# A change to a kernel

A Trainium2 kernel in raw Bass. Each change is traced through the code before it is run; then its result is given, and at the end why.

## The inputs

From the reference program:

~~~python
kernel_name = 'mk_cond_resid_d2_seqx_r8_5a005d'
~~~

The reference program's inputs, by name, type and shape:

~~~text
x: float32 [16, 128, 256]
cond_2048: float32 [16, 256]
L0_cond_W_ih: float32 [256, 768]
L0_cond_W_hh: float32 [256, 768]
L0_cond_b_ih: float32 [768]
L0_cond_b_hh: float32 [768]
L1_cond_ada_w: float32 [256, 1536]
L1_cond_ada_b: float32 [1536]
L1_cond_qkv_w: float32 [256, 6144]
L1_cond_qkv_b: float32 [6144]
L1_cond_out_w: float32 [2048, 256]
L1_cond_out_b: float32 [256]
L1_cond_ffn_w1: float32 [256, 1024]
L1_cond_ffn_b1: float32 [1024]
L1_cond_ffn_w2: float32 [1024, 256]
L1_cond_ffn_b2: float32 [256]
~~~

## The kernel

This version passes the check below. Parts that the changes do not touch are left out, as marked.

~~~python
import concourse.bass as bass
from concourse import mybir
from contextlib import ExitStack
P = 128
B, T, D = 16, 128, 256
KD = D // P
GATES = 3 * D
GM = GATES // P
H, DH = 16, 128
INNER = H * DH
MLP = 4 * D
FM = MLP // P
ADA = 6 * D // P
QUAD = 4
NG = B // QUAD
N = QUAD * T
BS = 8
NBL = T // BS
GB = KD * B
assert BS * B == P
EPS = 1e-6
SCALE = DH ** -0.5
CH = 2048
EARLY = 4
BI, BH, BA, BQ = 0, GM, 2 * GM, 2 * GM + ADA
BO = BQ + 3 * H
B1 = BO + KD
B2 = B1 + FM
NB = B2 + KD
SH1, SC1, G1, SH2, SC2, G2 = (i * KD for i in range(6))
def build(nc, x, cond, W_ih, W_hh, b_ih, b_hh, ada_w, ada_b, qkv_w, qkv_b, out_w, out_b,
          f1_w, f1_b, f2_w, f2_b, out):
    f32, f16 = mybir.dt.float32, mybir.dt.float16
    ALU, ACT, AX = mybir.AluOpType, mybir.ActivationFunctionType, mybir.AxisListType
    ctx = ExitStack()
    with ctx:
        def sb(name, shape, dt=f32, scope=ctx):
            return scope.enter_context(nc.sbuf_tensor(name, shape, dt))
        def sem(name):
            return ctx.enter_context(nc.semaphore(name))
        ident = sb("ident", [P, P])
        ident16 = sb("ident16", [P, P], f16)
        w_hi = sb("w_hi", [P, 10 * CH], f16)
        w_lo = sb("w_lo", [P, 10 * CH], f16)
        bT = sb("bT", [P, NB])
        ada = sb("ada", [P, ADA, B])
        gbo = sb("gbo", [P, KD, B])
        gb2 = sb("gb2", [P, KD, B])
# ... lines 49 to 52 left out
        gru = ExitStack()
        stage = sb("stage", [P, 2, CH], f32, gru)
        wg32 = sb("wg32", [P, 2, KD, GATES], f32, gru)
        adaw = stage[:, :, :].rearrange("p s c -> p (s c)")[:, 0:KD * 6 * D].rearrange("p (k c) -> p k c", k=KD)
# ... lines 57 to 59 left out
        whh_lo = sb("whh_lo", [P, KD, GATES], f16, gru)
        wih_hi = sb("wih_hi", [P, KD, GATES], f16, gru)
        wih_lo = sb("wih_lo", [P, KD, GATES], f16, gru)
        bx32 = sb("bx32", [P, GM, P], f32, gru)
        bx_hi = sb("bx_hi", [P, GM, P], f16, gru)
        bx_lo = sb("bx_lo", [P, GM, P], f16, gru)
        bx = sb("bx", [P, GM], f32, gru)
        bn32 = sb("bn32", [P, 2, BS, KD, B], f32, gru)
        condT = sb("condT", [P, KD, B], f32, gru)
        xin = sb("xin", [P, D], f32, gru)
        x32 = sb("x32", [P, 2, KD, P], f32, gru)
        xb_hi = sb("xb_hi", [P, KD, P], f16, gru)
        xb_lo = sb("xb_lo", [P, KD, P], f16, gru)
        grz = [sb(f"grz{i}", [P, 2, BS, 2 * GB], f16, gru) for i in (0, 1)]
        gnb = [sb(f"gnb{i}", [P, 2, BS, GB, 2], f16, gru) for i in (0, 1)]
        hs = sb("hs", [P, 2, BS, GB, 2], f32, gru)
        h_hi = sb("h_hi", [P, GB, 2], f16, gru)
        h_lo = sb("h_lo", [P, GB], f16, gru)
# ... lines 78 to 82 left out
        xrb = sb("xrb", [P, KD, P], f32, gru)
# ... lines 84 to 125 left out
        bank = [ctx.enter_context(nc.psum_tensor(f"bank{i}", [P, 512], f32)) for i in range(8)]
# ... lines 127 to 134 left out
        def sems(names):
            return [sem(n) for n in names.split()]
# ... lines 137 to 141 left out
        (r_mm, hn_mm, z_mm, r_ok, z_ok, oz_ok, n_ok, npre_ok, u_ok, hhi_ok, h32_ok, hlo_ok) = sems(
            "r_mm hn_mm z_mm r_ok z_ok oz_ok n_ok npre_ok u_ok hhi_ok h32_ok hlo_ok")
        xt_T, xt_32, xt_hi, xt_lo, rz_mm, nb_mm, rz_hi, nb_hi, rz_lo, nb_lo = sems(
            "xt_T xt_32 xt_hi xt_lo rz_mm nb_mm rz_hi nb_hi rz_lo nb_lo")
        xrb_ok, xr_ok, lb_T, lb_nat, lb_st, lb_a, lb_b, lb_c, lb_r, lb_xn, lb_B, lb_m, lb_y, lb_hi, lb_lo = sems(
            "xrb_ok xr_ok lb_T lb_nat lb_st lb_a lb_b lb_c lb_r lb_xn lb_B lb_m lb_y lb_hi lb_lo")
# ... lines 148 to 162 left out
        NC = len(chunks)
        def cols(at, n):
            return slice(at, at + n) if isinstance(at, int) else bass.ds(at, n)
# ... lines 166 to 173 left out
            def load_x(n):
                for t in range(BS):
                    sp.dma_start(xin[t * B:(t + 1) * B, :], x[:, n * BS + t, :]).then_inc(x_in, 16)
# ... lines 177 to 199 left out
        def _(pool):
# ... lines 201 to 204 left out
            pool.wait_ge(ident_ok, 1)
            nc.gpsimd.tensor_copy(ident16[:, :], ident[:, :]).then_inc(const_ok, 1)
            nc.gpsimd.memset(nhalf[:, :], -0.5).then_inc(const_ok, 1)
            mul, add, sub = ALU.mult, ALU.add, ALU.subtract
            gtt, gts = nc.gpsimd.tensor_tensor, nc.gpsimd.tensor_scalar
            def x_low(n):
                pool.wait_ge(xt_hi, n + 1)
                gtt(xb_lo[:, :, :], x32[:, n % 2, :, :], xb_hi[:, :, :], sub).then_inc(xt_lo, 1)
            def keep_rows(n):
                pool.wait_ge(xrb_ok, n + 1)
                nc.gpsimd.tensor_copy(xr[:, :, :, cols(n * BS, BS)].rearrange("p k b t -> p k t b"),
                                      xrb[:, :, :].rearrange("p k (t b) -> p k t b", b=B)).then_inc(xr_ok, 1)
            def row_stats(n):
                even_mean, even_m2, odd_mean, odd_m2 = (stb[:, i:i + 1] for i in (1, 2, 4, 5))
                pool.wait_ge(lb_st, n + 1)
                gtt(lb[:, 0:1], even_mean, odd_mean, add)
                gtt(lb[:, 1:2], even_mean, odd_mean, sub)
                gtt(lb[:, 2:3], even_m2, odd_m2, add).then_inc(lb_a, 1)
                pool.wait_ge(lb_a, n + 1)
                gts(lb[:, 3:4], lb[:, 0:1], 0.5, None, mul)
                gtt(lb[:, 4:5], lb[:, 1:2], lb[:, 1:2], mul)
                gts(lb[:, 5:6], lb[:, 2:3], 1.0 / D, EPS, mul, add).then_inc(lb_b, 1)
                pool.wait_ge(lb_b, n + 1)
                gts(lb[:, 4:5], lb[:, 4:5], 0.25, None, mul).then_inc(lb_c, 1)
                pool.wait_ge(lb_c, 2 * n + 1)
                gtt(lb[:, 6:7], lb[:, 4:5], lb[:, 5:6], add).then_inc(lb_c, 1)
                pool.wait_ge(lb_c, 2 * n + 2)
                gtt(lb[:, 7:8], lb[:, 6:7], nhalf[:, 0:1], ALU.pow).then_inc(lb_r, 1)
# ... lines 233 to 238 left out
            def split_chunk(c):
                at = slice(c * CH, (c + 1) * CH)
                pool.wait_ge(stage_in[c % 2], 16 * (c // 2 + 1))
                nc.gpsimd.tensor_copy(w_hi[:, at], stage[:, c % 2, :]).then_inc(chunk_hi, 1)
                pool.wait_ge(chunk_hi, c + 1)
                gtt(w_lo[:, at], stage[:, c % 2, :], w_hi[:, at], sub).then_inc(chunk_lo, 1)
            pool.wait_ge(const_ok, 2)
            x_low(0)
            for n in range(NBL + 1):
                if n > 0:
                    keep_rows(n - 1)
                if n < NBL - 1:
                    x_low(n + 1)
                if n > 0:
                    row_stats(n - 1)
                if n < NC:
# ... lines 255 to 274 left out
        def _(pe):
            def product(ps, w, a, start, stop):
                mm = nc.tensor.matmul
                mm(ps, w[0], a[0], start=start, stop=False, skip_group_check=True)
                mm(ps, w[1], a[0], start=False, stop=False, skip_group_check=True)
                return mm(ps, w[0], a[1], start=False, stop=stop, skip_group_check=True)
            def x_block_T(n):
                pe.wait_ge(x_in, (n + 1) * (16 * BS))
                if not (isinstance(n, int) and n == 0):
                    pe.wait_ge(xt_hi, n)
                for k in range(KD):
                    mm = nc.tensor.transpose(bank[1][:, k * P:(k + 1) * P], xin[:, k * P:(k + 1) * P], ident[:, :])
                mm.then_inc(xt_T, 1)
            def x_sums(n, ps, tiles, last_read, done, part_of=None):
                at = range(len(tiles)) if part_of is None else part_of
                if at[0] == 0:
                    if not (isinstance(n, int) and n == 0):
                        pe.wait_ge(last_read, n)
                    for half, first in ((bx_hi, True), (bx_lo, False)):
                        nc.tensor.matmul(ps[:, 0:len(tiles) * P], ident16[:, :], half[:, tiles[0]:tiles[-1] + 1, :],
                                         start=first, stop=False, skip_group_check=True)
                    pe.wait_ge(xt_lo, n + 1)
                for i in at:
                    w = slice(tiles[i] * P, (tiles[i] + 1) * P)
                    for k in range(KD):
                        mm = product(ps[:, i * P:(i + 1) * P], (wih_hi[:, k, w], wih_lo[:, k, w]),
                                     (xb_hi[:, k, :], xb_lo[:, k, :]), False, k == KD - 1)
                if at[-1] == len(tiles) - 1:
                    mm.then_inc(done, 1)
            def rows_T(n):
                pe.wait_ge(xrb_ok, n + 1)
                for k in range(KD):
                    mm = nc.tensor.transpose(bank[4][:, k * P:(k + 1) * P], xrb[:, k, :], ident[:, :])
                mm.then_inc(lb_T, 1)
            def rows_back(n):
                pe.wait_ge(lb_xn, n + 1)
                for k in range(KD):
                    mm = nc.tensor.transpose(bank[5][:, k * P:(k + 1) * P], xnb[:, k * P:(k + 1) * P], ident[:, :])
                mm.then_inc(lb_B, 1)
            RZ, NN = (0, 1, 2, 3), (4, 5)
            pe.wait_ge(ident_ok, 1)
            pe.wait_ge(rows_in, 16 * 8)
            nc.tensor.transpose(bank[0][:, 0:NB], brow[:, :], ident[0:NB, 0:NB])
            for k in range(KD):
                mm = nc.tensor.transpose(bank[0][:, P + k * B:P + (k + 1) * B], crow[:, k * P:(k + 1) * P],
                                         ident[0:B, 0:B])
            mm.then_inc(small_T, 1)
            x_block_T(0)
            pe.wait_ge(adaw_in, 16)
            pe.wait_ge(cond_ok, 1)
            for m in range(ADA):
                for k in range(KD):
                    mm = nc.tensor.matmul(bank[5][:, m * B:(m + 1) * B], adaw[:, k, m * P:(m + 1) * P],
                                          condT[:, k, :], start=(k == 0), stop=(k == KD - 1))
            mm.then_inc(ada_mm, 1)
            pe.wait_ge(bx_ok, 1)
            pe.wait_ge(const_ok, 1)
            pe.wait_ge(wg_lo, 2)
            x_sums(0, bank[2], RZ, rz_lo, rz_mm)
            x_sums(0, bank[3], NN, nb_lo, nb_mm)
            pe.wait_ge(bn_ok, 2)
            rb, hb, zb = bank[0], bank[6], bank[7]
            hb2 = hb[:, 0:2 * GB].rearrange("p (j s) -> p j s", s=2)
            def gru_step(r, s):
                t1 = r * BS + (s + 1)
                if s == 0:
                    pe.wait_ge(rz_lo, r + 1)
                    pe.wait_ge(nb_lo, r + 1)
                pe.wait_ge(oz_ok, t1)
                pe.wait_ge(npre_ok, t1)
                for i in (0, 1):
                    first = i == 0
                    nc.tensor.matmul(rb[:, 0:GB], ident16[:, :], grz[i][:, r % 2, s, 0:GB], start=first, stop=False,
                                     skip_group_check=True)
                    nc.tensor.matmul(zb[:, 0:GB], ident16[:, :], grz[i][:, r % 2, s, GB:2 * GB], start=first,
                                     stop=False, skip_group_check=True)
                    nc.tensor.matmul(hb[:, 0:2 * GB], ident16[:, :], gnb[i][:, r % 2, s, :, :], start=first,
                                     stop=False, skip_group_check=True)
                pe.wait_ge(hhi_ok, t1)
                for m0, out, done in ((0, lambda m: rb[:, m * B:(m + 1) * B], r_mm),
                                      (4, lambda m: hb2[:, m * B:(m + 1) * B, 0], hn_mm),
                                      (2, lambda m: zb[:, m * B:(m + 1) * B], z_mm)):
                    for m in range(2):
                        for k in range(KD):
                            w = slice((m0 + m) * P, (m0 + m + 1) * P)
                            for half in (whh_hi, whh_lo):
                                nc.tensor.matmul(out(m), half[:, k, w], h_hi[:, k * B:(k + 1) * B, 1], start=False,
                                                 stop=False, skip_group_check=True)
                    if m0 == 0:
                        pe.wait_ge(hlo_ok, t1)
                    for m in range(2):
                        for k in range(KD):
                            w = slice((m0 + m) * P, (m0 + m + 1) * P)
                            mm = nc.tensor.matmul(out(m), whh_hi[:, k, w], h_lo[:, k * B:(k + 1) * B], start=False,
                                                  stop=True, skip_group_check=True)
                    mm.then_inc(done, 1)
            def gru_block(r, rows, ahead):
                for s in range(BS):
                    gru_step(r, s)
                    if ahead and s == 0:
                        x_block_T(r + 1)
                    if rows and s == 1:
                        rows_T(r - 1)
                    if ahead and s in (2, 3):
                        x_sums(r + 1, bank[2], RZ, rz_lo, rz_mm, (0, 1) if s == 2 else (2, 3))
                    if rows and s == 4:
                        rows_back(r - 1)
                    if ahead and s == 5:
                        x_sums(r + 1, bank[3], NN, nb_lo, nb_mm)
            gru_block(0, False, True)
            with pe.Fori(1, NBL - 1) as r:
                gru_block(r, True, True)
            gru_block(NBL - 1, True, False)
            rows_T(NBL - 1)
            rows_back(NBL - 1)
            pe.wait_ge(lb_lo, NBL)
            pe.wait_ge(chunk_lo, NC)
            def layer_norm():
                with pe.Fori(0, NG) as q:
                    for u in (0, 1):
                        pe.wait_ge(ln_nat, q * 2)
                        pe.wait_ge(ln_in, q * 2 + (u + 1))
                        for i in range(2 * KD):
                            mm = nc.tensor.transpose(bank[u][:, i * P:(i + 1) * P], tin[:, u, i // KD, i % KD, :],
                                                     ident[:, :])
                        mm.then_inc(ln_T, 1)
                with pe.Fori(0, NG) as q:
                    for u in (0, 1):
                        pe.wait_ge(ln_xn, q * 2 + (u + 1))
                        pe.wait_ge(ln_y, q * 2)
                        for i in range(2 * KD):
                            k = i % KD
                            mm = nc.tensor.transpose(bank[2 + u][:, i * P:(i + 1) * P],
                                                     xn[:, u, i // KD, k * P:(k + 1) * P], ident[:, :])
                        mm.then_inc(ln_B, 1)
# ... lines 410 to 514 left out
        @block.scalar
        def _(act):
            copy, ident_f = ACT.Copy, ACT.Identity
            def x_full(n):
                act.wait_ge(xt_T, n + 1)
                if not (isinstance(n, int) and n < 2):
                    act.wait_ge(xrb_ok, n - 1)
                nc.scalar.activation(x32[:, n % 2, :, :], bank[1][:, 0:D].rearrange("p (k c) -> p k c", k=KD),
                                     copy).then_inc(xt_32, 1)
            def x_high(n):
                nc.scalar.activation(xb_hi[:, :, :], bank[1][:, 0:D].rearrange("p (k c) -> p k c", k=KD),
                                     copy).then_inc(xt_hi, 1)
            def rz_high(n):
                act.wait_ge(rz_mm, n + 1)
                nc.scalar.activation(grz[0][:, n % 2, :, :].rearrange("p t (m b) -> p m t b", b=B),
                                     bank[2][:, :].rearrange("p (m t b) -> p m t b", m=4, b=B), copy
                                     ).then_inc(rz_hi, 1)
            def nb_high(n):
                act.wait_ge(nb_mm, n + 1)
                for m in range(KD):
                    op = nc.scalar.activation(gnb[0][:, n % 2, :, m * B:(m + 1) * B, 1],
                                              bank[3][:, m * P:(m + 1) * P].rearrange("p (t b) -> p t b", b=B), copy)
                op.then_inc(nb_hi, 1)
            def rows_full(n):
                act.wait_ge(lb_T, n + 1)
                nc.scalar.activation(natb[:, :], bank[4][:, 0:D], copy).then_inc(lb_nat, 1)
            def y_high(n):
                act.wait_ge(lb_y, n + 1)
                for k in range(KD):
                    op = nc.scalar.activation(y_hi[:, k, :, cols(n * BS, BS)].rearrange("p b t -> p t b"),
                                              yb[:, k, :].rearrange("p (t b) -> p t b", b=B), copy)
                op.then_inc(lb_hi, 1)
            act.wait_ge(gatew_in, 32)
            nc.scalar.activation(wih_hi[:, :, :], wg32[:, 0, :, :], copy).then_inc(wg_hi, 1)
            nc.scalar.activation(whh_hi[:, :, :], wg32[:, 1, :, :], copy).then_inc(wg_hi, 1)
            x_full(0)
            x_high(0)
            rz_high(0)
            act.wait_ge(bn_ok, 1)
            nb_high(0)
            act.wait_ge(zeros_ok, 1)
            nc.scalar.activation(zg[:, 0:GM], bx[:, :], ACT.Sigmoid).then_inc(oz_ok, 1)
            def gru_block(r, rows, ahead):
                for s in range(BS):
                    t1 = r * BS + (s + 1)
                    act.wait_ge(r_mm, t1)
                    nc.scalar.activation(zr[:, :, 1], bank[0][:, 0:GB], ACT.Sigmoid).then_inc(r_ok, 1)
                    act.wait_ge(z_mm, t1)
                    nc.scalar.activation(zg[:, :], bank[7][:, 0:GB], ACT.Sigmoid).then_inc(z_ok, 1)
                    nc.scalar.activation(zz[:, :, 1], bank[7][:, 0:GB], ACT.Sigmoid, scale=-1.0).then_inc(oz_ok, 1)
                    act.wait_ge(npre_ok, t1 + 1)
                    nc.scalar.activation(nu[:, :, 0], npre[:, :, 1], ACT.Tanh).then_inc(n_ok, 1)
                    if ahead and s == 0:
                        x_full(r + 1)
                    if ahead and s == 1:
                        x_high(r + 1)
                    if rows and s == 1:
                        rows_full(r - 1)
                    if ahead and s == 4:
                        rz_high(r + 1)
                    if ahead and s == 5:
                        nb_high(r + 1)
                    if rows and s == 6:
                        y_high(r - 1)
            gru_block(0, False, True)
            with act.Fori(1, NBL - 1) as r:
                gru_block(r, True, True)
            gru_block(NBL - 1, True, False)
            rows_full(NBL - 1)
            y_high(NBL - 1)
            def layer_norm():
                with act.Fori(0, NG) as q:
                    for u in (0, 1):
                        act.wait_ge(ln_T, q * 2 + (u + 1))
                        nc.scalar.activation(nat[:, cols(q * QUAD + 2 * u, 2), :],
                                             bank[u][:, :].rearrange("p (j d) -> p j d", j=2), copy
                                             ).then_inc(ln_nat, 1)
                with act.Fori(0, NG) as q:
                    for u in (0, 1):
                        act.wait_ge(ln_y, q * 2 + (u + 1))
                        nc.scalar.activation(y_hi[:, :, cols(q * QUAD + 2 * u, 2), :].rearrange("p k j t -> p j k t"),
                                             yf[:, u, :, :, :], copy).then_inc(ln_hi, 1)
# ... lines 597 to 678 left out
        def _(dve):
# ... lines 680 to 688 left out
            dve.wait_ge(small_sb, 1)
            tt(bx[:, 0:4], bT[:, BI:BI + 4], bT[:, BH:BH + 4], ALU.add).then_inc(bx_a, 1)
            copy(bx[:, 4:6], bT[:, BI + 4:BI + 6]).then_inc(bx_a, 1)
            copy(bn32[:, :, :, :, :].rearrange("p r t k b -> p (r t) k b"),
                 bT[:, BH + 4:BH + 6].unsqueeze(1).unsqueeze(3).broadcast_to([P, 2 * BS, KD, B])).then_inc(bn_a, 1)
            dve.wait_ge(bx_a, 2)
            copy(bx32[:, :, :], bx[:, :].unsqueeze(2).broadcast_to([P, GM, P])).then_inc(bx_b, 1)
            dve.wait_ge(bn_a, 1)
            bn = bn32[:, :, :, :, :].rearrange("p r t k b -> p (r t k b)")
            nb = [g[:, :, :, :, 0].rearrange("p r t j -> p (r t j)") for g in gnb]
            copy(nb[0], bn).then_inc(bn_ok, 1)
            dve.wait_ge(bx_b, 1)
            copy(bx_hi[:, :, :], bx32[:, :, :]).then_inc(bx_c, 1)
            dve.wait_ge(bn_ok, 1)
            tt(nb[1], bn, nb[0], ALU.subtract).then_inc(bn_ok, 1)
            dve.wait_ge(bx_c, 1)
            tt(bx_lo[:, :, :], bx32[:, :, :], bx_hi[:, :, :], ALU.subtract).then_inc(bx_ok, 1)
            dve.wait_ge(cond_ok, 1)
            cond_row = condT[:, :, :].rearrange("p k b -> p (k b)")
            copy(hs[:, 1, BS - 1, :, 1], cond_row).then_inc(zeros_ok, 1)
            copy(h_hi[:, :, 1], cond_row).then_inc(hhi_ok, 1)
            dve.wait_ge(hhi_ok, 1)
            tt(h_lo[:, :], cond_row, h_hi[:, :, 1], ALU.subtract).then_inc(hlo_ok, 1)
            for n, (hi, lo) in enumerate(((wih_hi, wih_lo), (whh_hi, whh_lo))):
                dve.wait_ge(wg_hi, n + 1)
                tt(lo[:, :, :], wg32[:, n, :, :], hi[:, :, :], ALU.subtract).then_inc(wg_lo, 1)
            dve.wait_ge(ada_mm, 1)
            tt(ada[:, :, :], bank[5][:, 0:ADA * B].rearrange("p (m b) -> p m b", b=B),
               bT[:, BA:BA + ADA].unsqueeze(2).broadcast_to([P, ADA, B]), ALU.add).then_inc(ada_add, 1)
            dve.wait_ge(ada_add, 1)
            for sc in (SC1, SC2):
                nc.vector.tensor_scalar_add(ada[:, sc:sc + KD, :], ada[:, sc:sc + KD, :], 1.0).then_inc(ada_ok, 1)
            for dst, gate_tile, bias in ((gbo, G1, BO), (gb2, G2, B2)):
                tt(dst[:, :, :], ada[:, gate_tile:gate_tile + KD, :],
                   bT[:, bias:bias + KD].unsqueeze(2).broadcast_to([P, KD, B]), ALU.mult).then_inc(ada_ok, 1)
            def rz_low(n):
                dve.wait_ge(rz_hi, n + 1)
                for m in range(4):
                    at = slice(m * B, (m + 1) * B)
                    op = tt(grz[1][:, n % 2, :, at], bank[2][:, m * P:(m + 1) * P].rearrange("p (t b) -> p t b", b=B),
                            grz[0][:, n % 2, :, at], ALU.subtract)
                op.then_inc(rz_lo, 1)
            def nb_low(n):
                dve.wait_ge(nb_hi, n + 1)
                for m in range(KD):
                    at = slice(m * B, (m + 1) * B)
                    op = tt(gnb[1][:, n % 2, :, at, 1], bank[3][:, m * P:(m + 1) * P].rearrange(
                        "p (t b) -> p t b", b=B), gnb[0][:, n % 2, :, at, 1], ALU.subtract)
                op.then_inc(nb_lo, 1)
            def rows_sum(n):
                dve.wait_ge(h32_ok, (n + 1) * BS)
                if not (isinstance(n, int) and n == 0):
                    dve.wait_ge(xr_ok, n)
                    dve.wait_ge(lb_T, n)
                for k in range(KD):
                    op = tt(xrb[:, k, :].rearrange("p (t b) -> p t b", b=B),
                            x32[:, n % 2, k, :].rearrange("p (t b) -> p t b", b=B),
                            hs[:, n % 2, :, k * B:(k + 1) * B, 1], ALU.add)
                op.then_inc(xrb_ok, 1)
            def rows_stats(n):
                dve.wait_ge(lb_nat, n + 1)
                nc.vector.bn_stats(stb[:, :], natb[:, :]).then_inc(lb_st, 1)
            def rows_norm(n):
                dve.wait_ge(lb_r, n + 1)
                ts(xnb[:, :], natb[:, :], lb[:, 3:4], lb[:, 7:8], ALU.subtract, ALU.mult).then_inc(lb_xn, 1)
            def modulate(dst, src, tile, op, done, n):
                tt(dst[:, :, :].rearrange("p k (t b) -> p k t b", b=B), src.rearrange("p (k t b) -> p k t b", k=KD, b=B),
                   ada[:, tile:tile + KD, :].unsqueeze(2).broadcast_to([P, KD, BS, B]), op).then_inc(done, 1)
            def rows_scale(n):
                dve.wait_ge(lb_B, n + 1)
                modulate(ym, bank[5][:, 0:D], SC1, ALU.mult, lb_m, n)
            def rows_shift(n):
                dve.wait_ge(lb_m, n + 1)
                if not (isinstance(n, int) and n == 0):
                    dve.wait_ge(lb_lo, n)
                modulate(yb, ym[:, :, :].rearrange("p k c -> p (k c)"), SH1, ALU.add, lb_y, n)
            rz_low(0)
            nb_low(0)
            dve.wait_ge(ada_ok, 4)
            def gru_block(r, rows, ahead):
                for s in range(BS):
                    t1 = r * BS + (s + 1)
                    dve.wait_ge(r_ok, t1)
                    dve.wait_ge(hn_mm, t1)
                    nc.vector.tensor_tensor_scan(npre[:, :, :].rearrange("p j s -> p (j s)"),
                                                 zr[:, :, :].rearrange("p j s -> p (j s)"), bank[6][:, 0:2 * GB], 0.0,
                                                 ALU.mult, ALU.add).then_inc(npre_ok, 1)
                    dve.wait_ge(z_ok, t1)
                    before = hs[:, (r + 1) % 2, BS - 1, :, 1] if s == 0 else hs[:, r % 2, s - 1, :, 1]
                    tt(nu[:, :, 1], zg[:, :], before, ALU.mult).then_inc(u_ok, 1)
                    dve.wait_ge(u_ok, t1)
                    dve.wait_ge(n_ok, t1)
                    gates = (zz[:, :, :].rearrange("p j s -> p (j s)"), nu[:, :, :].rearrange("p j s -> p (j s)"),
                             0.0, ALU.mult, ALU.add)
                    nc.vector.tensor_tensor_scan(h_hi[:, :, :].rearrange("p j s -> p (j s)"), *gates
                                                 ).then_inc(hhi_ok, 1)
                    nc.vector.tensor_tensor_scan(hs[:, r % 2, s, :, :].rearrange("p j s -> p (j s)"), *gates
                                                 ).then_inc(h32_ok, 1)
                    dve.wait_ge(hhi_ok, t1 + 1)
                    dve.wait_ge(h32_ok, t1)
                    tt(h_lo[:, :], hs[:, r % 2, s, :, 1], h_hi[:, :, 1], ALU.subtract).then_inc(hlo_ok, 1)
                    if rows:
                        {0: rows_sum, 1: rows_stats, 3: rows_norm, 4: rows_scale, 6: rows_shift}.get(
                            s, lambda n: None)(r - 1)
                    if ahead and s == 5:
                        rz_low(r + 1)
                    if ahead and s == 6:
                        nb_low(r + 1)
            gru_block(0, False, True)
            with dve.Fori(1, NBL - 1) as r:
                gru_block(r, True, True)
            gru_block(NBL - 1, True, False)
            for stage_of in (rows_sum, rows_stats, rows_norm, rows_scale, rows_shift):
                stage_of(NBL - 1)
            def layer_norm():
                with dve.Fori(0, NG) as q:
                    for u in (0, 1):
# ... lines 806 to 913 left out
_INS = ["x", "cond_2048", "L0_cond_W_ih", "L0_cond_W_hh", "L0_cond_b_ih", "L0_cond_b_hh", "L1_cond_ada_w",
        "L1_cond_ada_b", "L1_cond_qkv_w", "L1_cond_qkv_b", "L1_cond_out_w", "L1_cond_out_b", "L1_cond_ffn_w1",
        "L1_cond_ffn_b1", "L1_cond_ffn_w2", "L1_cond_ffn_b2"]
def kernel(**inputs):
# ... lines 918 to 922 left out
    for name in _INS:
        a = _np.ascontiguousarray(inputs[name])
        arrays[f"in_{name}"] = a
        args.append(nc.dram_tensor(f"in_{name}", a.shape, mybir.dt.from_np(a.dtype), kind="ExternalInput").ap())
    args.append(nc.dram_tensor("out", (B, T, D), mybir.dt.float32, kind="ExternalOutput").ap())
# ... lines 928 to 931 left out
~~~

## The check

Each version is built for the chip and then run in the instruction-level simulator with its race detector on. The run must end, and the outputs must be finite and agree with the reference within bounds. A version can fail by a data race, a semaphore race, a deadlock, NaN or inf, wrong values, a read of memory that it has not written, or a refusal by the build. The simulator fills memory that was never written with NaN and refuses most reads of bytes that still belong to an earlier tile.

## Change 1, to the kernel above

~~~diff
--- before.py
+++ after.py
@@ -60,9 +60,9 @@
         whh_lo = sb("whh_lo", [P, KD, GATES], f16, gru)
         wih_hi = sb("wih_hi", [P, KD, GATES], f16, gru)
         wih_lo = sb("wih_lo", [P, KD, GATES], f16, gru)
-        bx32 = sb("bx32", [P, GM, P], f32, gru)
-        bx_hi = sb("bx_hi", [P, GM, P], f16, gru)
-        bx_lo = sb("bx_lo", [P, GM, P], f16, gru)
+        bx32 = sb("bx32", [P, BS * GM * B], f32, gru)
+        bx_hi = sb("bx_hi", [P, BS * GM * B], f16, gru)
+        bx_lo = sb("bx_lo", [P, BS * GM * B], f16, gru)
         bx = sb("bx", [P, GM], f32, gru)
         bn32 = sb("bn32", [P, 2, BS, KD, B], f32, gru)
         condT = sb("condT", [P, KD, B], f32, gru)
@@ -211,7 +211,7 @@
                 pool.wait_ge(xt_hi, n + 1)
                 gtt(xb_lo[:, :, :], x32[:, n % 2, :, :], xb_hi[:, :, :], sub).then_inc(xt_lo, 1)
             def keep_rows(n):
-                pool.wait_ge(xrb_ok, n + 1)
+                pool.wait_ge(xrb_ok, KD * (n + 1))
                 nc.gpsimd.tensor_copy(xr[:, :, :, cols(n * BS, BS)].rearrange("p k b t -> p k t b"),
                                       xrb[:, :, :].rearrange("p k (t b) -> p k t b", b=B)).then_inc(xr_ok, 1)
             def row_stats(n):
@@ -245,10 +245,10 @@
             pool.wait_ge(const_ok, 2)
             x_low(0)
             for n in range(NBL + 1):
+                if n < NBL - 1:
+                    x_low(n + 1)
                 if n > 0:
                     keep_rows(n - 1)
-                if n < NBL - 1:
-                    x_low(n + 1)
                 if n > 0:
                     row_stats(n - 1)
                 if n < NC:
@@ -285,24 +285,27 @@
                 for k in range(KD):
                     mm = nc.tensor.transpose(bank[1][:, k * P:(k + 1) * P], xin[:, k * P:(k + 1) * P], ident[:, :])
                 mm.then_inc(xt_T, 1)
-            def x_sums(n, ps, tiles, last_read, done, part_of=None):
-                at = range(len(tiles)) if part_of is None else part_of
-                if at[0] == 0:
-                    if not (isinstance(n, int) and n == 0):
-                        pe.wait_ge(last_read, n)
-                    for half, first in ((bx_hi, True), (bx_lo, False)):
-                        nc.tensor.matmul(ps[:, 0:len(tiles) * P], ident16[:, :], half[:, tiles[0]:tiles[-1] + 1, :],
-                                         start=first, stop=False, skip_group_check=True)
+            def x_bias(n, rz):
+                cut = BS * 2 * GB
+                ps, at, last_read = (bank[2], slice(0, cut), rz_lo) if rz else (bank[3], slice(cut, None), nb_lo)
+                if not (isinstance(n, int) and n == 0):
+                    pe.wait_ge(last_read, 2 * n if rz else n)
+                for half, first in ((bx_hi, True), (bx_lo, False)):
+                    nc.tensor.matmul(ps[:, 0:cut if rz else cut // 2], ident16[:, :], half[:, at], start=first,
+                                     stop=False, skip_group_check=True)
+            def x_tile(n, m):
+                if m == 4:
                     pe.wait_ge(xt_lo, n + 1)
-                for i in at:
-                    w = slice(tiles[i] * P, (tiles[i] + 1) * P)
-                    for k in range(KD):
-                        mm = product(ps[:, i * P:(i + 1) * P], (wih_hi[:, k, w], wih_lo[:, k, w]),
-                                     (xb_hi[:, k, :], xb_lo[:, k, :]), False, k == KD - 1)
-                if at[-1] == len(tiles) - 1:
-                    mm.then_inc(done, 1)
+                ps, i, width = (bank[2], m, 4 * B) if m < 4 else (bank[3], m - 4, 2 * B)
+                ps = ps[:, 0:BS * width].rearrange("p (t c) -> p t c", c=width)[:, :, i * B:(i + 1) * B]
+                w = slice(m * P, (m + 1) * P)
+                for k in range(KD):
+                    mm = product(ps, (wih_hi[:, k, w], wih_lo[:, k, w]), (xb_hi[:, k, :], xb_lo[:, k, :]), False,
+                                 k == KD - 1)
+                if m in (3, 5):
+                    mm.then_inc(nb_mm if m == 5 else rz_mm, 1)
             def rows_T(n):
-                pe.wait_ge(xrb_ok, n + 1)
+                pe.wait_ge(xrb_ok, (n + 1) * KD)
                 for k in range(KD):
                     mm = nc.tensor.transpose(bank[4][:, k * P:(k + 1) * P], xrb[:, k, :], ident[:, :])
                 mm.then_inc(lb_T, 1)
@@ -311,7 +314,6 @@
                 for k in range(KD):
                     mm = nc.tensor.transpose(bank[5][:, k * P:(k + 1) * P], xnb[:, k * P:(k + 1) * P], ident[:, :])
                 mm.then_inc(lb_B, 1)
-            RZ, NN = (0, 1, 2, 3), (4, 5)
             pe.wait_ge(ident_ok, 1)
             pe.wait_ge(rows_in, 16 * 8)
             nc.tensor.transpose(bank[0][:, 0:NB], brow[:, :], ident[0:NB, 0:NB])
@@ -320,35 +322,39 @@
                                          ident[0:B, 0:B])
             mm.then_inc(small_T, 1)
             x_block_T(0)
-            pe.wait_ge(adaw_in, 16)
-            pe.wait_ge(cond_ok, 1)
-            for m in range(ADA):
-                for k in range(KD):
-                    mm = nc.tensor.matmul(bank[5][:, m * B:(m + 1) * B], adaw[:, k, m * P:(m + 1) * P],
-                                          condT[:, k, :], start=(k == 0), stop=(k == KD - 1))
-            mm.then_inc(ada_mm, 1)
             pe.wait_ge(bx_ok, 1)
             pe.wait_ge(const_ok, 1)
+            pe.wait_ge(wg_lo, 1)
+            x_bias(0, False)
+            for m in (4, 5):
+                x_tile(0, m)
+            x_bias(0, True)
+            for m in range(4):
+                x_tile(0, m)
             pe.wait_ge(wg_lo, 2)
-            x_sums(0, bank[2], RZ, rz_lo, rz_mm)
-            x_sums(0, bank[3], NN, nb_lo, nb_mm)
+            def modulation(tiles):
+                for m in tiles:
+                    for k in range(KD):
+                        mm = nc.tensor.matmul(bank[5][:, m * B:(m + 1) * B], adaw[:, k, m * P:(m + 1) * P],
+                                              condT[:, k, :], start=(k == 0), stop=(k == KD - 1))
+                if tiles[-1] == ADA - 1:
+                    mm.then_inc(ada_mm, 1)
             pe.wait_ge(bn_ok, 2)
             rb, hb, zb = bank[0], bank[6], bank[7]
             hb2 = hb[:, 0:2 * GB].rearrange("p (j s) -> p j s", s=2)
-            def gru_step(r, s):
+            def gru_step(r, par, s):
                 t1 = r * BS + (s + 1)
                 if s == 0:
-                    pe.wait_ge(rz_lo, r + 1)
+                    pe.wait_ge(rz_lo, r * 2 + 2)
                     pe.wait_ge(nb_lo, r + 1)
                 pe.wait_ge(oz_ok, t1)
+                for ps, c in ((rb, 0), (zb, GB)):
+                    for i in (0, 1):
+                        nc.tensor.matmul(ps[:, 0:GB], ident16[:, :], grz[i][:, par, s, c:c + GB], start=(i == 0),
+                                         stop=False, skip_group_check=True)
                 pe.wait_ge(npre_ok, t1)
                 for i in (0, 1):
-                    first = i == 0
-                    nc.tensor.matmul(rb[:, 0:GB], ident16[:, :], grz[i][:, r % 2, s, 0:GB], start=first, stop=False,
-                                     skip_group_check=True)
-                    nc.tensor.matmul(zb[:, 0:GB], ident16[:, :], grz[i][:, r % 2, s, GB:2 * GB], start=first,
-                                     stop=False, skip_group_check=True)
-                    nc.tensor.matmul(hb[:, 0:2 * GB], ident16[:, :], gnb[i][:, r % 2, s, :, :], start=first,
+                    nc.tensor.matmul(hb[:, 0:2 * GB], ident16[:, :], gnb[i][:, par, s, :, :], start=(i == 0),
                                      stop=False, skip_group_check=True)
                 pe.wait_ge(hhi_ok, t1)
                 for m0, out, done in ((0, lambda m: rb[:, m * B:(m + 1) * B], r_mm),
@@ -368,23 +374,37 @@
                             mm = nc.tensor.matmul(out(m), whh_hi[:, k, w], h_lo[:, k * B:(k + 1) * B], start=False,
                                                   stop=True, skip_group_check=True)
                     mm.then_inc(done, 1)
-            def gru_block(r, rows, ahead):
+            def gru_block(r, par, rows, ahead):
                 for s in range(BS):
-                    gru_step(r, s)
-                    if ahead and s == 0:
-                        x_block_T(r + 1)
-                    if rows and s == 1:
+                    gru_step(r, par, s)
+                    if ahead:
+                        if s == 0:
+                            x_block_T(r + 1)
+                        elif s == 2:
+                            x_bias(r + 1, False)
+                            x_tile(r + 1, 4)
+                        elif s == 3:
+                            x_tile(r + 1, 5)
+                            x_bias(r + 1, True)
+                        elif s == 4:
+                            x_tile(r + 1, 0)
+                            x_tile(r + 1, 1)
+                        elif s == 5:
+                            x_tile(r + 1, 2)
+                        elif s == 6:
+                            x_tile(r + 1, 3)
+                    if rows and s == 2:
                         rows_T(r - 1)
-                    if ahead and s in (2, 3):
-                        x_sums(r + 1, bank[2], RZ, rz_lo, rz_mm, (0, 1) if s == 2 else (2, 3))
-                    if rows and s == 4:
+                    if rows and s == 5:
                         rows_back(r - 1)
-                    if ahead and s == 5:
-                        x_sums(r + 1, bank[3], NN, nb_lo, nb_mm)
-            gru_block(0, False, True)
-            with pe.Fori(1, NBL - 1) as r:
-                gru_block(r, True, True)
-            gru_block(NBL - 1, True, False)
+                    if not rows and s in (1, 4, 5, 7):
+                        pe.wait_ge(adaw_in, 16)
+                        modulation({1: (0, 1, 2), 4: (3, 4), 5: (5, 6, 7), 7: (8, 9, 10, 11)}[s])
+            gru_block(0, 0, False, True)
+            with pe.Fori(1, NBL - 2, 2) as r:
+                gru_block(r, 1, True, True)
+                gru_block(r + 1, 0, True, True)
+            gru_block(NBL - 1, 1, True, False)
             rows_T(NBL - 1)
             rows_back(NBL - 1)
             pe.wait_ge(lb_lo, NBL)
@@ -515,26 +535,23 @@
         @block.scalar
         def _(act):
             copy, ident_f = ACT.Copy, ACT.Identity
-            def x_full(n):
+            def x_full(n, par):
                 act.wait_ge(xt_T, n + 1)
                 if not (isinstance(n, int) and n < 2):
-                    act.wait_ge(xrb_ok, n - 1)
-                nc.scalar.activation(x32[:, n % 2, :, :], bank[1][:, 0:D].rearrange("p (k c) -> p k c", k=KD),
+                    act.wait_ge(xrb_ok, (n - 1) * KD)
+                nc.scalar.activation(x32[:, par, :, :], bank[1][:, 0:D].rearrange("p (k c) -> p k c", k=KD),
                                      copy).then_inc(xt_32, 1)
             def x_high(n):
                 nc.scalar.activation(xb_hi[:, :, :], bank[1][:, 0:D].rearrange("p (k c) -> p k c", k=KD),
                                      copy).then_inc(xt_hi, 1)
-            def rz_high(n):
+            def rz_high(n, par):
                 act.wait_ge(rz_mm, n + 1)
-                nc.scalar.activation(grz[0][:, n % 2, :, :].rearrange("p t (m b) -> p m t b", b=B),
-                                     bank[2][:, :].rearrange("p (m t b) -> p m t b", m=4, b=B), copy
+                nc.scalar.activation(grz[0][:, par, :, :], bank[2][:, :].rearrange("p (t c) -> p t c", t=BS), copy
                                      ).then_inc(rz_hi, 1)
-            def nb_high(n):
+            def nb_high(n, par):
                 act.wait_ge(nb_mm, n + 1)
-                for m in range(KD):
-                    op = nc.scalar.activation(gnb[0][:, n % 2, :, m * B:(m + 1) * B, 1],
-                                              bank[3][:, m * P:(m + 1) * P].rearrange("p (t b) -> p t b", b=B), copy)
-                op.then_inc(nb_hi, 1)
+                nc.scalar.activation(gnb[0][:, par, :, :, 1], bank[3][:, 0:BS * GB].rearrange("p (t c) -> p t c", t=BS),
+                                     copy).then_inc(nb_hi, 1)
             def rows_full(n):
                 act.wait_ge(lb_T, n + 1)
                 nc.scalar.activation(natb[:, :], bank[4][:, 0:D], copy).then_inc(lb_nat, 1)
@@ -547,14 +564,14 @@
             act.wait_ge(gatew_in, 32)
             nc.scalar.activation(wih_hi[:, :, :], wg32[:, 0, :, :], copy).then_inc(wg_hi, 1)
             nc.scalar.activation(whh_hi[:, :, :], wg32[:, 1, :, :], copy).then_inc(wg_hi, 1)
-            x_full(0)
+            x_full(0, 0)
             x_high(0)
-            rz_high(0)
             act.wait_ge(bn_ok, 1)
-            nb_high(0)
+            nb_high(0, 0)
+            rz_high(0, 0)
             act.wait_ge(zeros_ok, 1)
             nc.scalar.activation(zg[:, 0:GM], bx[:, :], ACT.Sigmoid).then_inc(oz_ok, 1)
-            def gru_block(r, rows, ahead):
+            def gru_block(r, par, rows, ahead):
                 for s in range(BS):
                     t1 = r * BS + (s + 1)
                     act.wait_ge(r_mm, t1)
@@ -564,22 +581,24 @@
                     nc.scalar.activation(zz[:, :, 1], bank[7][:, 0:GB], ACT.Sigmoid, scale=-1.0).then_inc(oz_ok, 1)
                     act.wait_ge(npre_ok, t1 + 1)
                     nc.scalar.activation(nu[:, :, 0], npre[:, :, 1], ACT.Tanh).then_inc(n_ok, 1)
-                    if ahead and s == 0:
-                        x_full(r + 1)
-                    if ahead and s == 1:
-                        x_high(r + 1)
-                    if rows and s == 1:
+                    if ahead:
+                        if s == 0:
+                            x_full(r + 1, 1 - par)
+                        elif s == 1:
+                            x_high(r + 1)
+                        elif s == 4:
+                            nb_high(r + 1, 1 - par)
+                        elif s == 6:
+                            rz_high(r + 1, 1 - par)
+                    if rows and s == 2:
                         rows_full(r - 1)
-                    if ahead and s == 4:
-                        rz_high(r + 1)
-                    if ahead and s == 5:
-                        nb_high(r + 1)
-                    if rows and s == 6:
+                    if rows and s == 7:
                         y_high(r - 1)
-            gru_block(0, False, True)
-            with act.Fori(1, NBL - 1) as r:
-                gru_block(r, True, True)
-            gru_block(NBL - 1, True, False)
+            gru_block(0, 0, False, True)
+            with act.Fori(1, NBL - 2, 2) as r:
+                gru_block(r, 1, True, True)
+                gru_block(r + 1, 0, True, True)
+            gru_block(NBL - 1, 1, True, False)
             rows_full(NBL - 1)
             y_high(NBL - 1)
             def layer_norm():
@@ -692,17 +711,21 @@
             copy(bn32[:, :, :, :, :].rearrange("p r t k b -> p (r t) k b"),
                  bT[:, BH + 4:BH + 6].unsqueeze(1).unsqueeze(3).broadcast_to([P, 2 * BS, KD, B])).then_inc(bn_a, 1)
             dve.wait_ge(bx_a, 2)
-            copy(bx32[:, :, :], bx[:, :].unsqueeze(2).broadcast_to([P, GM, P])).then_inc(bx_b, 1)
+            rz = BS * 2 * GB
+            for at, n_tiles, m0 in ((0, 4, 0), (rz, 2, 4)):
+                copy(bx32[:, at:at + BS * n_tiles * B].rearrange("p (t m b) -> p t m b", t=BS, m=n_tiles),
+                     bx[:, m0:m0 + n_tiles].unsqueeze(1).unsqueeze(3).broadcast_to([P, BS, n_tiles, B])
+                     ).then_inc(bx_b, 1)
             dve.wait_ge(bn_a, 1)
             bn = bn32[:, :, :, :, :].rearrange("p r t k b -> p (r t k b)")
             nb = [g[:, :, :, :, 0].rearrange("p r t j -> p (r t j)") for g in gnb]
             copy(nb[0], bn).then_inc(bn_ok, 1)
-            dve.wait_ge(bx_b, 1)
-            copy(bx_hi[:, :, :], bx32[:, :, :]).then_inc(bx_c, 1)
+            dve.wait_ge(bx_b, 2)
+            copy(bx_hi[:, :], bx32[:, :]).then_inc(bx_c, 1)
             dve.wait_ge(bn_ok, 1)
             tt(nb[1], bn, nb[0], ALU.subtract).then_inc(bn_ok, 1)
             dve.wait_ge(bx_c, 1)
-            tt(bx_lo[:, :, :], bx32[:, :, :], bx_hi[:, :, :], ALU.subtract).then_inc(bx_ok, 1)
+            tt(bx_lo[:, :], bx32[:, :], bx_hi[:, :], ALU.subtract).then_inc(bx_ok, 1)
             dve.wait_ge(cond_ok, 1)
             cond_row = condT[:, :, :].rearrange("p k b -> p (k b)")
             copy(hs[:, 1, BS - 1, :, 1], cond_row).then_inc(zeros_ok, 1)
@@ -712,39 +735,34 @@
             for n, (hi, lo) in enumerate(((wih_hi, wih_lo), (whh_hi, whh_lo))):
                 dve.wait_ge(wg_hi, n + 1)
                 tt(lo[:, :, :], wg32[:, n, :, :], hi[:, :, :], ALU.subtract).then_inc(wg_lo, 1)
-            dve.wait_ge(ada_mm, 1)
-            tt(ada[:, :, :], bank[5][:, 0:ADA * B].rearrange("p (m b) -> p m b", b=B),
-               bT[:, BA:BA + ADA].unsqueeze(2).broadcast_to([P, ADA, B]), ALU.add).then_inc(ada_add, 1)
-            dve.wait_ge(ada_add, 1)
-            for sc in (SC1, SC2):
-                nc.vector.tensor_scalar_add(ada[:, sc:sc + KD, :], ada[:, sc:sc + KD, :], 1.0).then_inc(ada_ok, 1)
-            for dst, gate_tile, bias in ((gbo, G1, BO), (gb2, G2, B2)):
-                tt(dst[:, :, :], ada[:, gate_tile:gate_tile + KD, :],
-                   bT[:, bias:bias + KD].unsqueeze(2).broadcast_to([P, KD, B]), ALU.mult).then_inc(ada_ok, 1)
-            def rz_low(n):
-                dve.wait_ge(rz_hi, n + 1)
-                for m in range(4):
-                    at = slice(m * B, (m + 1) * B)
-                    op = tt(grz[1][:, n % 2, :, at], bank[2][:, m * P:(m + 1) * P].rearrange("p (t b) -> p t b", b=B),
-                            grz[0][:, n % 2, :, at], ALU.subtract)
-                op.then_inc(rz_lo, 1)
-            def nb_low(n):
+            def modulation():
+                dve.wait_ge(ada_mm, 1)
+                tt(ada[:, :, :], bank[5][:, 0:ADA * B].rearrange("p (m b) -> p m b", b=B),
+                   bT[:, BA:BA + ADA].unsqueeze(2).broadcast_to([P, ADA, B]), ALU.add).then_inc(ada_add, 1)
+                dve.wait_ge(ada_add, 1)
+                for sc in (SC1, SC2):
+                    nc.vector.tensor_scalar_add(ada[:, sc:sc + KD, :], ada[:, sc:sc + KD, :], 1.0).then_inc(ada_ok, 1)
+                for dst, gate_tile, bias in ((gbo, G1, BO), (gb2, G2, B2)):
+                    tt(dst[:, :, :], ada[:, gate_tile:gate_tile + KD, :],
+                       bT[:, bias:bias + KD].unsqueeze(2).broadcast_to([P, KD, B]), ALU.mult).then_inc(ada_ok, 1)
+            def rz_low(n, par, half):
+                t, c = slice(half * BS // 2, (half + 1) * BS // 2), BS * GB
+                if half == 0:
+                    dve.wait_ge(rz_hi, n + 1)
+                tt(grz[1][:, par, t, :], bank[2][:, half * c:(half + 1) * c].rearrange("p (t c) -> p t c", t=BS // 2),
+                   grz[0][:, par, t, :], ALU.subtract).then_inc(rz_lo, 1)
+            def nb_low(n, par):
                 dve.wait_ge(nb_hi, n + 1)
-                for m in range(KD):
-                    at = slice(m * B, (m + 1) * B)
-                    op = tt(gnb[1][:, n % 2, :, at, 1], bank[3][:, m * P:(m + 1) * P].rearrange(
-                        "p (t b) -> p t b", b=B), gnb[0][:, n % 2, :, at, 1], ALU.subtract)
-                op.then_inc(nb_lo, 1)
-            def rows_sum(n):
-                dve.wait_ge(h32_ok, (n + 1) * BS)
-                if not (isinstance(n, int) and n == 0):
-                    dve.wait_ge(xr_ok, n)
-                    dve.wait_ge(lb_T, n)
-                for k in range(KD):
-                    op = tt(xrb[:, k, :].rearrange("p (t b) -> p t b", b=B),
-                            x32[:, n % 2, k, :].rearrange("p (t b) -> p t b", b=B),
-                            hs[:, n % 2, :, k * B:(k + 1) * B, 1], ALU.add)
-                op.then_inc(xrb_ok, 1)
+                tt(gnb[1][:, par, :, :, 1], bank[3][:, 0:BS * GB].rearrange("p (t c) -> p t c", t=BS),
+                   gnb[0][:, par, :, :, 1], ALU.subtract).then_inc(nb_lo, 1)
+            def rows_sum(n, par, k):
+                if k == 0:
+                    dve.wait_ge(h32_ok, (n + 1) * BS)
+                    if not (isinstance(n, int) and n == 0):
+                        dve.wait_ge(xr_ok, n)
+                tt(xrb[:, k, :].rearrange("p (t b) -> p t b", b=B),
+                   x32[:, par, k, :].rearrange("p (t b) -> p t b", b=B),
+                   hs[:, par, :, k * B:(k + 1) * B, 1], ALU.add).then_inc(xrb_ok, 1)
             def rows_stats(n):
                 dve.wait_ge(lb_nat, n + 1)
                 nc.vector.bn_stats(stb[:, :], natb[:, :]).then_inc(lb_st, 1)
@@ -762,10 +780,10 @@
                 if not (isinstance(n, int) and n == 0):
                     dve.wait_ge(lb_lo, n)
                 modulate(yb, ym[:, :, :].rearrange("p k c -> p (k c)"), SH1, ALU.add, lb_y, n)
-            rz_low(0)
-            nb_low(0)
-            dve.wait_ge(ada_ok, 4)
-            def gru_block(r, rows, ahead):
+            nb_low(0, 0)
+            for half in (0, 1):
+                rz_low(0, 0, half)
+            def gru_block(r, par, rows, ahead):
                 for s in range(BS):
                     t1 = r * BS + (s + 1)
                     dve.wait_ge(r_ok, t1)
@@ -774,7 +792,7 @@
                                                  zr[:, :, :].rearrange("p j s -> p (j s)"), bank[6][:, 0:2 * GB], 0.0,
                                                  ALU.mult, ALU.add).then_inc(npre_ok, 1)
                     dve.wait_ge(z_ok, t1)
-                    before = hs[:, (r + 1) % 2, BS - 1, :, 1] if s == 0 else hs[:, r % 2, s - 1, :, 1]
+                    before = hs[:, 1 - par, BS - 1, :, 1] if s == 0 else hs[:, par, s - 1, :, 1]
                     tt(nu[:, :, 1], zg[:, :], before, ALU.mult).then_inc(u_ok, 1)
                     dve.wait_ge(u_ok, t1)
                     dve.wait_ge(n_ok, t1)
@@ -782,24 +800,31 @@
                              0.0, ALU.mult, ALU.add)
                     nc.vector.tensor_tensor_scan(h_hi[:, :, :].rearrange("p j s -> p (j s)"), *gates
                                                  ).then_inc(hhi_ok, 1)
-                    nc.vector.tensor_tensor_scan(hs[:, r % 2, s, :, :].rearrange("p j s -> p (j s)"), *gates
+                    nc.vector.tensor_tensor_scan(hs[:, par, s, :, :].rearrange("p j s -> p (j s)"), *gates
                                                  ).then_inc(h32_ok, 1)
-                    dve.wait_ge(hhi_ok, t1 + 1)
                     dve.wait_ge(h32_ok, t1)
-                    tt(h_lo[:, :], hs[:, r % 2, s, :, 1], h_hi[:, :, 1], ALU.subtract).then_inc(hlo_ok, 1)
+                    tt(h_lo[:, :], hs[:, par, s, :, 1], h_hi[:, :, 1], ALU.subtract).then_inc(hlo_ok, 1)
                     if rows:
-                        {0: rows_sum, 1: rows_stats, 3: rows_norm, 4: rows_scale, 6: rows_shift}.get(
-                            s, lambda n: None)(r - 1)
-                    if ahead and s == 5:
-                        rz_low(r + 1)
-                    if ahead and s == 6:
-                        nb_low(r + 1)
-            gru_block(0, False, True)
-            with dve.Fori(1, NBL - 1) as r:
-                gru_block(r, True, True)
-            gru_block(NBL - 1, True, False)
-            for stage_of in (rows_sum, rows_stats, rows_norm, rows_scale, rows_shift):
-                stage_of(NBL - 1)
+                        if s < KD:
+                            rows_sum(r - 1, 1 - par, s)
+                        elif s in rows_stage:
+                            rows_stage[s](r - 1)
+                    elif s == BS - 1:
+                        modulation()
+                    if ahead and s == 4:
+                        nb_low(r + 1, 1 - par)
+                    if ahead and s in (6, 7):
+                        rz_low(r + 1, 1 - par, s - 6)
+            rows_stage = {2: rows_stats, 4: rows_norm, 5: rows_scale, 6: rows_shift}
+            gru_block(0, 0, False, True)
+            with dve.Fori(1, NBL - 2, 2) as r:
+                gru_block(r, 1, True, True)
+                gru_block(r + 1, 0, True, True)
+            gru_block(NBL - 1, 1, True, False)
+            for k in range(KD):
+                rows_sum(NBL - 1, 1, k)
+            for s in rows_stage:
+                rows_stage[s](NBL - 1)
             def layer_norm():
                 with dve.Fori(0, NG) as q:
                     for u in (0, 1):
~~~

### Trace

1. The diff in order, without judgement.
 - `bx32`, `bx_hi`, `bx_lo` become flat `[P, BS * GM * B]`, which is 8·6·16 = 768 columns. The old size was GM·P = 768.
 - Pool: `keep_rows` waits `xrb_ok` at `KD * (n + 1)`, and `x_low(n + 1)` moves ahead of `keep_rows(n - 1)`.
 - PE: `x_sums` splits into `x_bias` and `x_tile`, with banks 2 and 3 laid out by time step. `rows_T` waits `(n + 1) * KD`. The ada product moves into block 0, in bank 5. `gru_step` takes `par` and starts banks 0 and 7 before its `npre_ok` wait. The row stages move to later steps.
 - ACT: `x_full` waits `xrb_ok` at `(n - 1) * KD`. `nb_high` now comes before `rz_high`, each one instruction. `rows_full` is at s = 2 and `y_high` at s = 7.
 - DVE: `bx_b` counts 2 and `rz_lo` counts 2 per block. `rows_sum` is split over k, each part incrementing `xrb_ok`. The `hhi_ok` wait before `h_lo` and the `lb_T` wait are removed. `modulation()` goes to the end of block 0.
 - All three GRU loops are unrolled by two with `Fori(1, NBL - 2, 2)`.

2. Do the loops cover the blocks? NBL = 128/8 = 16. `Fori(1, 14, 2)` gives r = 1, 3, …, 13, and the bodies cover r and r + 1, hence 1 to 14. Block 0 and block 15 are outside. Parities: odd r gets par 1, even gets 0, and 15 gets 1. The coverage is exact.

3. Is the bias layout consistent? `cut = BS * 2 * GB` = 8·2·32 = 512, so bank 2 is full. The DVE writes the rz part as (t, m, b) over 0:512 and the n part over 512:768. `x_tile` uses width 64 for m < 4 and 32 for m = 4, 5, with `i * B` inside it. `rz_high` reads (t, 64), which matches `grz`'s last extent 2·GB = 64; `nb_high` reads (t, 32). `rz_low` half h reads columns h·256 onward, four steps of 64. These agree, and `bx_hi` waits `bx_b` at 2.

4. Does `x_tile` read `xb_lo` before it exists? `if m == 4: pe.wait_ge(xt_lo, n + 1)` sits at the first tile issued, in both the prologue and the blocks, so later tiles follow that wait on the same queue. Bank reuse waits `rz_lo` at `2 * n` and `nb_lo` at n; two increments and one per block make these the right totals.

5. Is the delayed ada product supplied? Its tiles are (0,1,2), (3,4), (5,6,7), (8..11), which is ADA = 12, and `ada_mm` fires after tile 11 at s = 7. The DVE's `modulation()` waits for it after its own step 7, whose `hlo_ok` and earlier increments need nothing from `ada_mm`. PE's dropped `cond_ok` wait is covered: the DVE increments `hhi_ok` only after `cond_ok`, and PE waits `hhi_ok` in step 0. Overwriting of `adaw`'s stage bytes depends on `load_chunk`, which is left out.

6. Does `h_lo` read a finished `h_hi` without the `hhi_ok` wait? It still has `dve.wait_ge(h32_ok, t1)`, set by the scan issued right after the `h_hi` scan. The Trainium skill's PSUM page describes the VectorE queue as strict FIFO, and its Vector page says the next operation does not normally start until the pipe empties, so the second scan's completion follows the first's.

7. Can `rows_sum(n)` overwrite `xrb` while `rows_T(n - 1)` reads it, now that the `lb_T` wait is gone? `rows_stats(n - 1)` earlier on the DVE waits `lb_nat` at n, and ACT raises that only after `lb_T` at n. The order stands. The Pool reader is still held by `xr_ok`.

8. Now the `xrb_ok` count. Its printed increments are in `rows_sum(n, par, k)`, one each, two per block. The consumer in `x_full` is `act.wait_ge(xrb_ok, (n - 1) * KD)`. ACT calls `x_full(r + 1, 1 - par)` at s = 0 of block r, so it waits for `xrb_ok` ≥ 2r. When does the DVE reach 2r? In block r it runs `if s < KD: rows_sum(r - 1, 1 - par, s)`: k = 0 after step 0 and k = 1 after step 1.

9. Block 0 by hand. `x_full(1, 1)` has the Python int n = 1, which is below 2, so it has no such wait. `rows` is false, and `xrb_ok` stays 0. Block 0 proceeds.

10. Block 1 by hand, r = 1, par = 1.
 - s = 0, t1 = 9: ACT does `r_ok`, `z_ok`, `oz_ok`, then Tanh and `n_ok` = 9. Next it enters `x_full(2, 0)`. Here n is a loop expression, or the int 2 if unrolled; neither form skips the guard. It waits `xrb_ok` ≥ (2 − 1)·2 = 2.
 - DVE at s = 0: both scans, `h_lo`, then `rows_sum(0, 0, 0)`. Its `h32_ok` ≥ 8 holds. `xrb_ok` = 1.
 - DVE at s = 1, t1 = 10: `dve.wait_ge(r_ok, t1)` needs `r_ok` = 10. The second `rows_sum`, k = 1, lies behind this wait.
 - ACT raises `r_ok` to 10 only at its s = 1, behind the `x_full` wait.

11. Can anything break this cycle? The queue of ACT runs its waits in order, so the Sigmoid of s = 1 cannot pass `x_full`. PE may finish `r_mm` = 10, but that does not increment `r_ok`. Pool's `keep_rows(0)` also waits `xrb_ok` ≥ 2 and adds nothing to it. The old code raised `xrb_ok` once, at s = 0, for both k, so the old wait of n − 1 = 1 was met there. Splitting k over s = 0 and s = 1 while keeping `x_full` at s = 0 closes a loop: ACT waits on the DVE's k = 1, and the DVE waits on ACT's `r_ok` 10. It does not depend on timing.

12. Remaining places, briefly. Starting banks 0 and 7 before `npre_ok` is held by `oz_ok` at t1, which ACT raises after reading both banks in the previous step. Moving `x_low` ahead of `keep_rows` only needs `xt_hi`, which does not wait on `xr_ok`. Neither fails earlier than block 1.

13. Weighing: the layout and the removed waits close. The cycle in block 1 between `x_full(2)` and `rows_sum(0, …, 1)` is certain on every schedule, with `xrb_ok` stopped at 1 against a wait of 2. A stop with every engine waiting is forecast, before any output is written.

Verdict before the run: it deadlocks (chance of passing: 3 in 100).

### Result

The version deadlocked.

~~~text
DeadlockException: Deadlock detected!
simulate(): machine quiescent with 56 timeline(s) still parked — deadlock:
  core 0 I-104: parked on SemWait { wait: SyncWait { sync_type: semaphore, id: 125, ant_name: Some("chunk_lo"), wait_mode: sem_ge_imm, wait_value: Some(2), wait_reg: None }, receive_overhead_ns: 0 }
  core 0 I-1315: parked on SemWait { wait: SyncWait { sync_type: semaphore, id: 131, ant_name: Some("oz_ok"), wait_mode: sem_ge_reg, wait_value: None, wait_reg: Some("PE_tmp_1312") }, receive_overhead_ns: 29 }
~~~

## Trying a fix

Steps 8 to 11 already found this cycle. `oz_ok` in I-1315 is PE's register-valued wait, fed by ACT, which is held at `x_full(2, 0)`; `chunk_lo` at 2 in I-104 likely belongs to a stage load awaiting Pool. `x_full` must follow `rows_sum` with k = 1.

~~~diff
--- before.py
+++ after.py
@@ -583,7 +583,7 @@
                     nc.scalar.activation(nu[:, :, 0], npre[:, :, 1], ACT.Tanh).then_inc(n_ok, 1)
                     if ahead:
-                        if s == 0:
+                        if s == 1:
                             x_full(r + 1, 1 - par)
-                        elif s == 1:
+                        elif s == 2:
                             x_high(r + 1)
                         elif s == 4:
~~~

At s = 1 ACT has raised `n_ok` before it enters `x_full`, so the DVE can finish that step and bring `xrb_ok` to 2r. `x_high` at s = 2 needs only PE's gates of that step, issued before `x_tile(r + 1, 4)`, and precedes `rows_full`. All counts stay. The main risks are a race around the removed `hhi_ok` wait and the left-out `adaw` overlay; the printed orders outweigh them. Chance of passing: 83 in 100.

The patched version passed the check.

The pass confirms that the cycle is gone; the chip was not tried. Moving `x_full` and `x_high` one step later cures the fault and gives up their earlier start. The forecast's "needs only PE's gates of that step" is false: ACT first waits for the DVE's `npre_ok` too. Nor "must" `x_full` move: `rows_sum` with k = 1 at s = 0 would also break this cycle (not run). The `chunk_lo` reading and the `adaw` risk were guesses at left-out lines.

## Why change 1 failed

The rule is that a wait may ask only for increments whose supplier does not need a later signal of the waiting queue. `act.wait_ge(xrb_ok, (n - 1) * KD)` counts both parts of `rows_sum`, and a queue runs its waits in order. Before the change, one increment after DVE step 0 covered both k, and ACT had already raised all that this step needed.

A chip would hang too (not run): the Trainium skill's debugging page lists an unsatisfiable set of semaphore waits as a cause of hangs.

The trace in hindsight. Steps 8 to 11 decided it; their counts of 2, 1 and 10 hold.

Step 13, "the removed waits close", says more than the trace checked: the diff also drops `dve.wait_ge(ada_ok, 4)`, which step 1 omits and no step examines. The patched version passed without it, so the check found no fault there.

Step 12, "which does not wait on `xr_ok`", is false indirectly: `x_full(3)` wants `xrb_ok` 4, and `rows_sum(1)` wants `xr_ok` 1. It still closes, since `keep_rows(0)` precedes `x_low(3)` on Pool.

Step 11 has Pool waiting in `keep_rows(0)`; `x_low(2)` comes first and blocks there.

Step 5 left the `adaw` overwrite to `load_chunk`, whose lines are left out; the patched version's pass reports no fault there. Step 13's "before any output is written" also leans on left-out lines.

To carry over. When one semaphore increment is split over several steps of a loop, find the step that supplies the last increment. Then check that no engine waits for the new total ahead of a signal of its own that this supplier needs.
